# Prefetch buffers of the final residual pass: early fetch of the last batch's rows, a shifted buffer assignment for the other blocks, and output stores split over two queues

A Trainium2 kernel in Tile, reviewed for correctness before it was run.

## The reference

~~~python
import numpy as np
import jax
import jax.numpy as jnp
def _softmax(x, axis=-1):
    return jax.nn.softmax(x, axis=axis)
def _gelu(x):
    return jax.nn.gelu(x, approximate=True)
def _silu(x):
    return jax.nn.silu(x)
def _sigmoid(x):
    return jax.nn.sigmoid(x)
def _layernorm(x, axis=-1, eps=1e-05):
    m = jnp.mean(x, axis=axis, keepdims=True)
    v = jnp.var(x, axis=axis, keepdims=True)
    return (x - m) / jnp.sqrt(v + eps)
def _scatter_add(tgt, idx, src, axis=0):
    return tgt.at[idx].add(src)
def _segment_sum(src, seg, n):
    return jax.ops.segment_sum(src, seg, n)
kernel_name = 'mk_recurrent_d1_jaxref_r4_273680'
def setup_inputs(seed: int=0):
    np.random.seed(seed)
    _w = jnp.asarray
    def _L0_attn_setup():
        import jax, jax.numpy as jnp
        import numpy as np
        B, S, D, H, DOUT = (4, 512, 256, 4, 256)
        key = jax.random.key(seed)
        ks = jax.random.split(key, 11)
        x = jax.random.normal(ks[0], (B, S, D), dtype=jnp.float32)
        phase = jax.random.normal(ks[1], (H, D), dtype=jnp.float32) * 0.02
        sc = 1.0 / np.sqrt(D)
        Wq = jax.random.normal(ks[2], (D, H * D), dtype=jnp.float32) * sc
        bq = jnp.zeros((H * D,), dtype=jnp.float32)
        Wk = jax.random.normal(ks[3], (D, H * D), dtype=jnp.float32) * sc
        bk = jnp.zeros((H * D,), dtype=jnp.float32)
        Wv = jax.random.normal(ks[4], (D, H * D), dtype=jnp.float32) * sc
        bv = jnp.zeros((H * D,), dtype=jnp.float32)
        Wo = jax.random.normal(ks[5], (H * D, DOUT), dtype=jnp.float32) / np.sqrt(H * D)
        bo = jnp.zeros((DOUT,), dtype=jnp.float32)
        return {'x': x, 'phase': phase, 'Wq': Wq, 'bq': bq, 'Wk': Wk, 'bk': bk, 'Wv': Wv, 'bv': bv, 'Wo': Wo, 'bo': bo}
    _L0_attn_in = _L0_attn_setup()
    def _L0_ffn_setup():
        import jax, jax.numpy as jnp
        import numpy as np
        B, T, D, E, FF, K = (4, 256, 256, 8, 512, 2)
        SINKHORN_ITERS = 3
        def _sinkhorn(log_alpha, iters=SINKHORN_ITERS):
            for _ in range(iters):
                log_alpha = log_alpha - jax.nn.logsumexp(log_alpha, axis=-1, keepdims=True)
                log_alpha = log_alpha - jax.nn.logsumexp(log_alpha, axis=-2, keepdims=True)
            gates = jnp.exp(log_alpha)
            return gates / (jnp.sum(gates, axis=-1, keepdims=True) + 1e-08)
        key = jax.random.key(seed)
        ks = jax.random.split(key, 7)
        scale = 0.02
        return {'x': jax.random.normal(ks[0], (B, T, D), dtype=jnp.float32), 'router_w': jax.random.normal(ks[1], (E, D), dtype=jnp.float32) * scale, 'router_b': jnp.zeros((E,), dtype=jnp.float32), 'temperature': jnp.ones((1,), dtype=jnp.float32) * 0.5, 'wg': jax.random.normal(ks[2], (E, D, FF), dtype=jnp.float32) * scale, 'wp': jax.random.normal(ks[3], (E, D, FF), dtype=jnp.float32) * scale, 'wo': jax.random.normal(ks[4], (E, FF, D), dtype=jnp.float32) * scale}
    _L0_ffn_in = _L0_ffn_setup()
    _d = {'L0_attn_x': _L0_attn_in['x'], 'L0_attn_phase': _L0_attn_in['phase'], 'L0_attn_Wq': _L0_attn_in['Wq'], 'L0_attn_bq': _L0_attn_in['bq'], 'L0_attn_Wk': _L0_attn_in['Wk'], 'L0_attn_bk': _L0_attn_in['bk'], 'L0_attn_Wv': _L0_attn_in['Wv'], 'L0_attn_bv': _L0_attn_in['bv'], 'L0_attn_Wo': _L0_attn_in['Wo'], 'L0_attn_bo': _L0_attn_in['bo'], 'L0_ffn_router_w': _L0_ffn_in['router_w'], 'L0_ffn_router_b': _L0_ffn_in['router_b'], 'L0_ffn_temperature': _L0_ffn_in['temperature'], 'L0_ffn_wg': _L0_ffn_in['wg'], 'L0_ffn_wp': _L0_ffn_in['wp'], 'L0_ffn_wo': _L0_ffn_in['wo']}
    _x0 = _d['L0_attn_x']
    _d['L0_attn_x'] = jax.random.normal(jax.random.fold_in(jax.random.key(seed), 1), (8, 1024, 256), dtype=_x0.dtype)
    del _x0
    return _d
def reference(L0_attn_x, L0_attn_phase, L0_attn_Wq, L0_attn_bq, L0_attn_Wk, L0_attn_bk, L0_attn_Wv, L0_attn_bv, L0_attn_Wo, L0_attn_bo, L0_ffn_router_w, L0_ffn_router_b, L0_ffn_temperature, L0_ffn_wg, L0_ffn_wp, L0_ffn_wo):
    def _L0_attn_ref(x, phase, Wq, bq, Wk, bk, Wv, bv, Wo, bo):
        import jax, jax.numpy as jnp
        import numpy as np
        B, S, D, H, DOUT = (4, 512, 256, 4, 256)
        b, s, d = x.shape
        h = phase.shape[0]
        q = (x @ Wq + bq).reshape(b, s, h, d)
        k = (x @ Wk + bk).reshape(b, s, h, d)
        v = (x @ Wv + bv).reshape(b, s, h, d)
        c, sn = (jnp.cos(phase), jnp.sin(phase))
        qr, qi = (q * c, q * sn)
        kr, ki = (k * c, k * sn)
        scale = 1.0 / np.sqrt(d)
        scores = (jnp.einsum('bshd,bsgd->bshg', qr, kr) + jnp.einsum('bshd,bsgd->bshg', qi, ki)) * scale
        attn = jax.nn.softmax(scores, axis=-1)
        out = jnp.einsum('bshg,bsgd->bshd', attn, v)
        out = jnp.swapaxes(out, 1, 2).reshape(b, s, h * d)
        return out @ Wo + bo
    def _L0_ffn_ref(x, router_w, router_b, temperature, wg, wp, wo):
        import jax, jax.numpy as jnp
        import numpy as np
        B, T, D, E, FF, K = (4, 256, 256, 8, 512, 2)
        SINKHORN_ITERS = 3
        def _sinkhorn(log_alpha, iters=SINKHORN_ITERS):
            for _ in range(iters):
                log_alpha = log_alpha - jax.nn.logsumexp(log_alpha, axis=-1, keepdims=True)
                log_alpha = log_alpha - jax.nn.logsumexp(log_alpha, axis=-2, keepdims=True)
            gates = jnp.exp(log_alpha)
            return gates / (jnp.sum(gates, axis=-1, keepdims=True) + 1e-08)
        temp = jnp.maximum(temperature, 0.1)
        scores = (jnp.einsum('btd,ed->bte', x, router_w) + router_b) / temp
        gates = _sinkhorn(scores)
        topk_vals, topk_idx = jax.lax.top_k(gates, K)
        topk_gates = topk_vals / (jnp.sum(topk_vals, axis=-1, keepdims=True) + 1e-08)
        g = jax.nn.relu(jnp.einsum('btd,edf->btef', x, wg))
        p = jnp.einsum('btd,edf->btef', x, wp)
        all_out = jnp.einsum('btef,efd->bted', g * p, wo)
        gathered = jnp.take_along_axis(all_out, topk_idx[..., None], axis=2)
        expert_out = jnp.sum(gathered * topk_gates[..., None], axis=2)
        return x + expert_out
    x = L0_attn_x
    xn = _layernorm(x, axis=-1)
    s = _L0_attn_ref(xn, L0_attn_phase, L0_attn_Wq, L0_attn_bq, L0_attn_Wk, L0_attn_bk, L0_attn_Wv, L0_attn_bv, L0_attn_Wo, L0_attn_bo)
    g = _silu(_L0_ffn_ref(xn, L0_ffn_router_w, L0_ffn_router_b, L0_ffn_temperature, L0_ffn_wg, L0_ffn_wp, L0_ffn_wo))
    x = x + s * g
    return x
_drawn_inputs = setup_inputs
def setup_inputs(seed=0):
    import zlib
    import numpy as np
    out = dict(_drawn_inputs(seed))
    spreads = {'L0_attn_bq': (0.0, 0.363),
     'L0_attn_bk': (0.0, 0.357),
     'L0_attn_bv': (0.0, 0.1),
     'L0_attn_bo': (0.0, 0.1),
     'L0_ffn_router_b': (0.0, 0.8)}
    factors = {'L0_attn_phase': 8.0,
     'L0_ffn_router_w': 7.379,
     'L0_ffn_wg': 7.833,
     'L0_ffn_wp': 6.482,
     'L0_ffn_wo': 6.469}
    for name, (base, spread) in spreads.items():
        noise = np.random.default_rng([zlib.crc32(name.encode()), seed]).standard_normal(out[name].shape)
        drawn = base * np.exp(spread * noise) if base else spread * noise
        out[name] = jnp.asarray(drawn.astype(out[name].dtype))
    for name, factor in factors.items():
        out[name] = (out[name] * factor).astype(out[name].dtype)
    return out
~~~

## The kernel before

This version passed the check below.

Parts that the change does not touch are left out, as marked.

~~~python
import math
from contextlib import ExitStack, nullcontext
import concourse.bass as bass
import concourse.tile as tile
from concourse import bass_isa, mybir
from concourse._compat import with_exitstack
from concourse.masks import make_identity
F32 = mybir.dt.float32
AF = mybir.ActivationFunctionType
ALU = mybir.AluOpType
AX = mybir.AxisListType
PSUM = bass.MemoryType.PSUM
DRAM = bass.MemoryType.DRAM
P = 128
LN_EPS = 1e-05
GATE_EPS = 1e-08
SINKHORN_ITERS = 3
TWO_PI = 2.0 * math.pi
PI2_A = 6.28125
PI2_B = 0.0019350051879882812
PI2_C = TWO_PI - PI2_A - PI2_B
ROUND = 1.5 * 2.0**23
SIN_MAX = 3.1415925
# ... lines 24 to 44 left out
):
    nc = tc.nc
    B, S, D = x.shape
    H = phase.shape[0]
    E, _, FF = ffn_g.shape
    HD = H * D
    KD = D // P
    KF = FF // P
    R = HD // D
    J = P // R
    NT = S // P
    T = B * NT
    TB = 4
    HH = H * H
    NL = E + HH
    K = 2
    G = 256
    M = G // P
    N = (K * B * S) // G + E - 1
    SURE = N - 3
    pairs = [(0, 1), (2, 3), (0, 2), (1, 3), (0, 3), (1, 2)]
    LW = P // 4
    assert D == KD * P and KD == 2 and R == H == 4 and NT == 2 * TB and NL <= LW
    const = ctx.enter_context(tc.tile_pool(name="const", bufs=1))
    small = ctx.enter_context(tc.tile_pool(name="small", bufs=2))
    att = ctx.enter_context(tc.tile_pool(name="att", bufs=2))
    queries = ctx.enter_context(tc.tile_pool(name="queries", bufs=1))
    dram = ctx.enter_context(tc.tile_pool(name="dram", bufs=1, space=DRAM))
    ps_y = ctx.enter_context(tc.tile_pool(name="ps_y", bufs=2, space=PSUM))
    ps_gp = ctx.enter_context(tc.tile_pool(name="ps_gp", bufs=2, space=PSUM))
    ps_out = ctx.enter_context(tc.tile_pool(name="ps_out", bufs=2, space=PSUM))
    ps_tr = ctx.enter_context(tc.tile_pool(name="ps_tr", bufs=2, space=PSUM))
    def rows_of(a, b: int, first: int):
        return a[b * S + first * P : b * S + (first + TB) * P].rearrange(
            "(t p) d -> p t d", p=P
        )
    def block_of(a, blk: int):
        return a[blk * TB * P : (blk + 1) * TB * P].rearrange("(p t) d -> p (t d)", t=TB)
    ident = const.tile([P, P], F32, name="ident")
    column = const.tile([P, P], F32, name="column")
    nc.vector.memset(column[:, :1], 0.0)
    n = 1
    while n < P:
        nc.vector.tensor_scalar(column[:, n : 2 * n], column[:, :n], float(n), None, ALU.add)
        n *= 2
    partition = const.tile([P, J], F32, name="partition")
    nc.vector.transpose(partition, column[:, :J])
    for i in range(1, R):
        quarter = partition[i * J : (i + 1) * J]
        nc.vector.tensor_scalar(quarter, quarter, float(i * J), None, ALU.add)
    nc.vector.tensor_scalar(ident, column, partition[:, :1], None, ALU.is_equal)
    ones = const.tile([P, P], F32, name="ones")
    nc.vector.memset(ones, 1.0)
    eps = const.tile([P, 1], F32, name="eps")
    nc.vector.memset(eps, LN_EPS)
    rank = const.tile([P, E], F32, name="rank")
    for e in range(E):
        nc.vector.memset(rank[:, e : e + 1], float(E - e))
    itemp = const.tile([P, 1], F32, name="itemp")
    nc.scalar.dma_start(itemp, temperature.partition_broadcast(P))
    onerow = const.tile([P, J], F32, name="onerow")
# ... lines 106 to 109 left out
    w_qk = queries.tile([P, KD, 2, HD], F32, tag="w_qk", name="w_qk")
    for n, w in enumerate((wq, wk)):
        nc.scalar.dma_start(w_qk[:, :, n, :], w.rearrange("(k p) n -> p k n", p=P))
    mixrow = const.tile([P, len(pairs), D], F32, name="mixrow")
    lin = const.tile([P, KD, LW], F32, name="lin")
    nc.vector.memset(lin, 0.0)
    off = const.tile([P, NL], F32, name="off")
    w_vo = const.tile([P, KD, R, H * D], F32, name="w_vo")
    b_vo = const.tile([P, H, D], F32, name="b_vo")
    lg = const.tile([P, T, NL], F32, name="lg")
    PC = 8
    place = [
        const.tile([P, PC], mybir.dt.int32, name=f"place_{n}") for n in range(K * T // PC)
    ]
    owner = const.tile([1, N], mybir.dt.int32, name="owner")
    first_spare = const.tile([1, 1], mybir.dt.int32, name="first_spare")
    xT_d = dram.tile([B, P, NT, D], F32, name="xT_d")
    xn_d = dram.tile([B * S + G, D], F32, name="xn_d")
    z_d = dram.tile([B * S + G, D], F32, name="z_d")
    LE = 128
    LATE = 3
    KEPT = 3
    list_d = dram.tile([N * G, LE], F32, name="list_d")
    s_d = dram.tile([B * S, D], F32, name="s_d")
    def fetch_setup(pool):
        rows = pool.tile([4 * H * KD, P], F32, name="rows")
# ... lines 136 to 138 left out
        ))):
            nc.sync.dma_start(rows[n * n8 : (n + 1) * n8], v)
        rw = pool.tile([E, D], F32, name="rw")
        nc.sync.dma_start(rw, router_w)
        nc.sync.dma_start(off[:, :E], router_b.partition_broadcast(P))
        return rows, rw
    def setup_scores(pool, rows, rw):
        n8 = H * KD
        nc.vector.tensor_scalar_max(itemp, itemp, 0.1)
        nc.vector.reciprocal(itemp, itemp)
        pt = ps_tr.tile([P, 512], F32, tag="tr", name="ptr_rows")
        nc.tensor.transpose(pt[:, : 4 * n8], rows, ident[: 4 * n8, : 4 * n8])
        cols = const.tile([P, 4, H, KD], F32, name="cols")
        nc.vector.tensor_copy(cols.rearrange("p a h c -> p (a h c)"), pt[:, : 4 * n8])
        ph, bqT, bkT, bvT = (cols[:, n] for n in range(4))
        pt = ps_tr.tile([P, 512], F32, tag="tr", name="ptr_rw")
# ... lines 155 to 162 left out
        for name, turn in (("cos", 0.25), ("sin", 0.0)):
            n = pool.tile([P, H, KD], F32, name=f"turns_{name}")
            t = pool.tile([P, H, KD], F32, name=f"trig_{name}")
            if turn:
                nc.vector.tensor_scalar(n, ph, 1.0 / TWO_PI, turn, ALU.mult, ALU.add)
                nc.vector.tensor_scalar(n, n, ROUND, None, ALU.add)
            else:
                nc.vector.tensor_scalar(n, ph, 1.0 / TWO_PI, ROUND, ALU.mult, ALU.add)
            nc.vector.tensor_scalar(n, n, ROUND, None, ALU.subtract)
            nc.vector.scalar_tensor_tensor(t, n, -PI2_A, ph, ALU.mult, ALU.add)
            nc.vector.scalar_tensor_tensor(t, n, -PI2_B, t, ALU.mult, ALU.add)
            nc.vector.scalar_tensor_tensor(t, n, -PI2_C, t, ALU.mult, ALU.add)
            if turn:
                nc.vector.tensor_scalar(t, t, TWO_PI * turn, None, ALU.add)
            clipped = nc.vector.tensor_scalar(t, t, SIN_MAX, -SIN_MAX, ALU.min, ALU.max)
            nc.scalar.activation(t, t, AF.Sin)
            trig.append(t)
        newest["trig"] = clipped
        wT = [pool.tile([P, H, KD, D], F32, name=f"wT_{which}") for which in range(2)]
# ... lines 182 to 188 left out
        mix = pool.tile([P, KD, H, H], F32, name="mix")
        mbk = pool.tile([P, KD, H, H], F32, name="mbk")
        mbq = pool.tile([P, KD, H, H], F32, name="mbq")
        mbb = pool.tile([P, KD, H, H], F32, name="mbb")
        tmp = pool.tile([P, H, H], F32, name="mix_tmp")
        def first(a, c):
            return a[:, :, c].unsqueeze(2).to_broadcast([P, H, H])
        def second(a, c):
            return a[:, :, c].unsqueeze(1).to_broadcast([P, H, H])
        for c in range(KD):
            nc.vector.tensor_tensor(mix[:, c], first(cos, c), second(cos, c), ALU.mult)
            nc.vector.tensor_tensor(tmp, first(sin, c), second(sin, c), ALU.mult)
            nc.vector.tensor_tensor(mix[:, c], mix[:, c], tmp, ALU.add)
        for at in range(0, len(pairs), 2):
            pm = ps_y.tile([P, 512], F32, tag="y", name=f"pm_{at}")
            for n in range(2):
                h, g = pairs[at + n]
                for c in range(KD):
                    diag = pool.tile([P, P], F32, tag="diag", name="diag", bufs=4)
                    nc.vector.tensor_scalar(diag, ident, mix[:, c, h, g : g + 1], None, ALU.mult)
                    cs = n * D + c * P
                    nc.tensor.matmul(pm[:, cs : cs + P], ones, diag, start=True, stop=True)
            nc.scalar.copy(mixrow[:, at : at + 2].rearrange("p n d -> p (n d)"), pm)
        for c in range(KD):
            nc.vector.tensor_scalar(mix[:, c], mix[:, c], 1.0 / math.sqrt(D), None, ALU.mult)
            nc.vector.tensor_tensor(mbk[:, c], mix[:, c], second(bkT, c), ALU.mult)
            nc.vector.tensor_tensor(mbq[:, c], mix[:, c], first(bqT, c), ALU.mult)
            nc.vector.tensor_tensor(mbb[:, c], mbk[:, c], first(bqT, c), ALU.mult)
        pl = ps_tr.tile([P, 512], F32, tag="tr", name="pl_off")
        for c in range(KD):
# ... lines 219 to 226 left out
        lk = pool.tile([P, KD, H, H], F32, name="lk")
        for which, m in ((0, mbk), (1, mbq)):
            pl = ps_tr.tile([P, 512], F32, tag="tr", name=f"pl_lin_{which}")
            for k in range(KD):
                for a in range(H):
                    at = (k * H + a) * H
                    for c in range(KD):
                        nc.tensor.matmul(
                            pl[:, at : at + H],
                            wT[which][:, a, c, k * P : (k + 1) * P],
                            m[:, c, a] if which == 0 else m[:, c, :, a],
                            start=(c == 0),
                            stop=(c == KD - 1),
                        )
            flat = pl[:, : KD * HH]
            if which == 0:
                nc.vector.tensor_copy(lk.rearrange("p k h g -> p (k h g)"), flat)
            else:
                nc.vector.tensor_tensor(
                    lin[:, :, E:NL].rearrange("p k (h g) -> p k h g", h=H),
# ... lines 247 to 249 left out
                )
        return bvT
    def turned(wT, part, name):
        for h in range(H):
            pt = ps_tr.tile([P, 512], F32, tag="tr", name=f"ptr_{name}_{h}")
            for c in range(KD):
                for k in range(KD):
# ... lines 257 to 259 left out
                    )
            copy = nc.scalar.copy if h % 2 else nc.vector.tensor_copy
            copy(wT[:, h].rearrange("p c e -> p (c e)"), pt)
    def setup_values(bvT):
        w_v = att.tile([P, KD, HD], F32, tag="qk", name="w_v")
        with tc.issue_after(newest["rstd"].ins):
            nc.scalar.dma_start(w_v, wv.rearrange("(k p) n -> p k n", p=P))
        wvT = att.tile([P, H, KD, D], F32, tag="qk", name="wT_v")
        w_o = []
        for n in range(2):
            t = att.tile([P, R, D], F32, tag="u", name=f"w_o_{n}")
# ... lines 271 to 274 left out
        bo_all = att.tile([P, D], F32, tag="junk", name="bo_all")
        nc.gpsimd.dma_start(bo_all[:1], bo.unsqueeze(0))
        share = att.tile([P, D], F32, tag="junk", name="bo_share")
        nc.vector.memset(share[:1, :J], 1.0 / R)
        bvx = att.tile([P, H, KD, J], F32, tag="mixer", name="bvx")
# ... lines 280 to 282 left out
        for i in range(R):
            for k in range(KD):
                for half in range(2):
                    pw = ps_y.tile([P, 512], F32, tag="y", name=f"pw_{i}_{k}_{half}")
                    for gg in range(2):
                        g = half * 2 + gg
                        for c in range(KD):
# ... lines 290 to 295 left out
                            )
                    with tc.issue_after(newest["shares"].ins) if i >= R // 2 else nullcontext():
                        nc.scalar.copy(w_vo[:, k, i, half * 512 : (half + 1) * 512], pw)
                yield
        for half in range(2):
            pb = ps_y.tile([P, 512], F32, tag="y", name=f"pb_vo_{half}")
# ... lines 302 to 324 left out
    def fetch_rows(blk: int, pool, tag: str, bufs: int):
        b, first = blk * TB // NT, blk * TB % NT
        xt = x_tiles[blk] = pool.tile([P, TB, D], F32, tag=tag, name=f"x_{blk}", bufs=bufs)
        nc.sync.dma_start(xt, rows_of(x_rows, b, first))
    def prepare(blk: int, pool):
        b, first = blk * TB // NT, blk * TB % NT
        xt = x_tiles[blk]
        if blk < KEPT:
            xT = turned_rows[blk] = att.tile(
                [P, TB, KD, P], F32, tag="xTa", name=f"xTa_{blk}", bufs=KEPT
            )
        else:
            xT = pool.tile([P, TB, KD, P], F32, tag="xT", name=f"xT_{blk}", bufs=6)
        xT_tiles[blk] = xT
        stats = small.tile([P, TB, 6], F32, tag="stats", name=f"stats_{blk}")
        mv = small.tile([P, TB, 2], F32, tag="mv", name=f"mv_{blk}")
        rstd = small.tile([P, TB], F32, tag="rstd", name=f"rstd_{blk}")
        shift = small.tile([P, TB], F32, tag="shift", name=f"shift_{blk}")
        for t in range(TB):
            with tc.issue_after(newest["trig"].ins) if not blk else nullcontext():
                nc.vector.bn_stats(stats[:, t, :], xt[:, t, :])
            nc.vector.bn_aggr(mv[:, t, :], stats[:, t, :])
        norm = nc.scalar.activation(rstd, mv[:, :, 1], AF.Sqrt, bias=eps)
# ... lines 348 to 351 left out
        for t in range(0, TB, 2):
            pt = ps_tr.tile([P, 2, KD, P], F32, tag="tr", name=f"ptr_x_{blk}_{t}")
            for n in range(2):
                xn = xt[:, t + n, :]
                if n:
                    nc.scalar.activation(
                        xn, xn, AF.Identity, bias=shift[:, t + n : t + n + 1],
                        scale=rstd[:, t + n : t + n + 1],
                    )
                else:
                    nc.vector.tensor_scalar(
                        xn, xn, mv[:, t, 0:1], rstd[:, t : t + 1], ALU.subtract, ALU.mult
# ... lines 364 to 372 left out
        if blk >= KEPT:
            nc.gpsimd.dma_start(
                xT_d[b][:, first : first + TB], xT.rearrange("p t k c -> p t (k c)")
            )
        stored.append(
            nc.gpsimd.dma_start(block_of(xn_d, blk), xt.rearrange("p t d -> p (t d)"))
        )
    def linear(blk: int, pool):
        pl = ps_gp.tile([P, TB * P], F32, tag="gp", name=f"pl_{blk}")
# ... lines 382 to 391 left out
        lT = pool.tile([P, TB * P], F32, tag="lT", name=f"lT_{blk}", bufs=1)
        nc.scalar.copy(lT, pl)
        pt = ps_gp.tile([P, TB, 4, LW], F32, tag="gp", name=f"ptr_l_{blk}")
# ... lines 395 to 404 left out
    def route(pool, hot, entries):
        full = [P, T, E]
        four = [P, B, NT, E]
        def tmp(shape, name):
            return pool.tile(shape, F32, name=name)
        def per_tile(a):
            return a.unsqueeze(2).to_broadcast(full)
        def by_batch(a):
            return a.rearrange("p (b t) e -> p b t e", b=B)
        def by_expert(a):
            return a.rearrange("p (b t) e -> p b e t", b=B)
        def per_expert(a):
            return a.unsqueeze(2).to_broadcast(four)
        la, ex = tmp(full, "r_la"), tmp(full, "r_ex")
        rm, rs = tmp([P, T], "r_rm"), tmp([P, T], "r_rs")
        cm, cg, cs = tmp([P, B, E], "r_cm"), tmp([P, B, E], "r_cg"), tmp([P, B, E], "r_cs")
        def flat(a):
            return a.rearrange("p b e -> p (b e)")
        nc.vector.tensor_scalar(la, lg[:, :, :E], itemp, None, ALU.mult)
        share = ex
        nc.vector.tensor_reduce(rm, la, AX.X, ALU.max)
# ... lines 426 to 432 left out
        nc.vector.tensor_reduce(cm, by_expert(la), AX.X, ALU.max)
        nc.gpsimd.partition_all_reduce(flat(cg), flat(cm), P, bass_isa.ReduceOp.max)
        yield
        nc.vector.tensor_tensor(by_batch(la), by_batch(la), per_expert(cg), ALU.subtract)
        newest["shares"] = nc.scalar.activation(share, la, AF.Exp)
        yield
        for turn in range(SINKHORN_ITERS):
# ... lines 440 to 443 left out
            nc.vector.tensor_reduce(cm, by_expert(share), AX.X, ALU.add)
            newest["columns"] = nc.gpsimd.partition_all_reduce(
                flat(cs), flat(cm), P, bass_isa.ReduceOp.add
            )
# ... lines 448 to 478 left out
    def order(pool, hot, keep, placed):
        KT = K * T
        full = [P, E, KT]
        flags = hot.rearrange("p e k t -> p e (k t)")
        before = pool.tile(full, F32, name="o_before")
# ... lines 484 to 492 left out
        count = pool.tile([P, J], F32, name="o_count")
        nc.vector.memset(count, 0.0)
        nc.vector.tensor_copy(count[:, :E], before[:, :, KT - 1])
        turn = [pool.tile([P, J], F32, name=f"o_turn_{n}") for n in range(3)]
        nc.vector.transpose(turn[0], count)
        now, step = turn[0], 1
        while step < J:
            then = turn[1] if now is not turn[1] else turn[2]
            nc.vector.tensor_copy(then[:, :step], now[:, :step])
            nc.vector.tensor_tensor(
# ... lines 503 to 506 left out
        within = pool.tile([P, J], F32, name="o_within")
        nc.vector.transpose(within, turn[0])
        quarter = pool.tile([P, R, E], F32, name="o_quarter")
        sums = pool.tile([P, R, E], F32, name="o_sums")
# ... lines 511 to 514 left out
        pq = ps_gp.tile([P, R * E], F32, tag="gp", name="pq")
# ... lines 516 to 519 left out
        total, prior = pool.tile([P, E], F32, name="o_total"), pool.tile([P, E], F32, name="o_prior")
# ... lines 521 to 526 left out
        tiles = pool.tile([P, 4, E], F32, name="o_tiles")
        nc.vector.tensor_scalar(
            tiles[:, 0], total, 1.0 / G, 0.5 - 0.5 / G, ALU.mult, ALU.add
        )
        nc.vector.tensor_scalar(tiles[:, 0], tiles[:, 0], ROUND, None, ALU.add)
        nc.vector.tensor_scalar(tiles[:, 0], tiles[:, 0], ROUND, None, ALU.subtract)
        for n, step in enumerate((1, 2, 4)):
            nc.vector.tensor_copy(tiles[:, n + 1, :step], tiles[:, n, :step])
# ... lines 535 to 539 left out
        col = pool.tile([1, N], F32, name="o_col")
        past = pool.tile([1, N, E], F32, name="o_past")
# ... lines 542 to 547 left out
        nc.vector.tensor_reduce(col, past, AX.X, ALU.add)
        nc.vector.tensor_scalar(owner, col, float(E - 1), None, ALU.min)
        nc.vector.tensor_copy(first_spare, col[:, SURE : SURE + 1])
        base = pool.tile([P, E], F32, name="o_base")
# ... lines 552 to 557 left out
        row = pool.tile([P, KT], F32, name="o_row")
# ... lines 559 to 561 left out
    def pairs_of(entries):
        return entries[:, : K * T * 2].rearrange("p (k t c) -> p k t c", k=K, c=2)
    def scatter(entries, row):
        for n, piece in enumerate(place):
            with tc.issue_after(newest["dot"].ins) if n else nullcontext():
                nc.vector.tensor_copy(piece, row[:, n * PC : (n + 1) * PC])
            for c in range(PC):
                at = n * PC + c
                put = nc.gpsimd.indirect_dma_start(
                    list_d,
                    bass.IndirectOffsetOnAxis(ap=piece[:, c : c + 1], axis=0),
                    entries[:, at * 2 : at * 2 + LE],
                    None,
                )
                tc.declare_no_dep(put.ins, group="entries", reason="each row has one place")
                tc.add_to_no_dep_group("entries", put.ins)
            yield
    def score(tile_no: int, xT, t: int, sc):
        qk = att.tile([P, 2, H, D], F32, tag="qk", name=f"qk_{tile_no}")
        flat = qk.rearrange("p n h d -> p (n h d)")
        w = w_qk.rearrange("p k n c -> p k (n c)")
        for c in range(2 * HD // 512):
            cols = slice(c * 512, (c + 1) * 512)
            py = ps_y.tile([P, 512], F32, tag="y", name=f"py_{tile_no}_{c}")
# ... lines 586 to 595 left out
        def dot(h, g, k):
            junk = att.tile([P, D], F32, tag="junk", name="junk")
# ... lines 598 to 619 left out
        for n, k in enumerate(by_two):
            w = k.shape[1]
            kx = att.tile([P, 2, 2, D], F32, tag="kx", name=f"kx_{tile_no}_{n}")
# ... lines 623 to 634 left out
    def soften(sc):
        a = sc.rearrange("p t (h g) -> p (t h) g", h=H)
        full = [P, TB * H, H]
        m = small.tile([P, TB * H], F32, tag="scm", name="scm")
# ... lines 639 to 646 left out
    def value(tile_no: int, xT, t: int, sc, s_out):
        weigh = beside_experts[0]
        if not weigh:
            mixer = att.tile([P, H, H, J], F32, tag="mixer", name=f"mixer_{tile_no}")
# ... lines 651 to 657 left out
        u = att.tile([P, H * D], F32, tag="u", name=f"u_{tile_no}")
        for half in range(2):
            cols = slice(half * 512, (half + 1) * 512)
            pu = ps_tr.tile([P, 512], F32, tag="tr", name=f"pu_{tile_no}_{half}")
# ... lines 662 to 674 left out
        po = ps_out.tile([P, 512], F32, tag="out", name=f"po_s_{tile_no}")
        if weigh:
            w = att.tile([P, H, D], F32, tag="w", name=f"w_{tile_no}", bufs=1)
            for h in range(H):
                for g in range(H):
                    part, share = u[:, g * D : (g + 1) * D], sc[:, t, h * H + g : h * H + g + 1]
                    if g:
                        nc.vector.scalar_tensor_tensor(
                            w[:, h], part, share, w[:, h], ALU.mult, ALU.add
                        )
                    else:
                        nc.vector.tensor_scalar(w[:, h], part, share, None, ALU.mult)
            yield
            for h in reversed(range(H)):
                nc.tensor.matmul(
                    po[h * J : (h + 1) * J, :D], onerow, w[:, h], start=True, stop=True
                )
        else:
            for g in range(H):
                nc.tensor.matmul(
# ... lines 695 to 702 left out
    def fetch_turned(blk: int):
        b, first = blk * TB // NT, blk * TB % NT
        xT = turned_rows[blk] = att.tile([P, TB, KD, P], F32, tag="xTa", name=f"xTa_{blk}", bufs=KEPT)
        nc.sync.dma_start(
            xT.rearrange("p t k c -> p t (k c)"), xT_d[b][:, first : first + TB]
        )
    scored = {}
    def values_of(blk: int):
        b, first = blk * TB // NT, blk * TB % NT
        xT, sc = scored.pop(blk)
        s_out = att.tile([P, TB, D], F32, tag="s_out", name=f"s_out_{blk}")
        for t in range(TB):
            yield value(blk * TB + t, xT, t, sc, s_out)
        if b == B - 1:
            attended_rows[blk] = s_out
            return
        for h in range(H):
            nc.sync.dma_start(reshaped(s_d, blk, h), s_out[h * J : (h + 1) * J])
        if first + TB == NT:
            attended.add(b)
    def reshaped(a, blk: int, h: int):
        b, first = blk * TB // NT, blk * TB % NT
        rows = a[b * S : (b + 1) * S].rearrange(
            "(q t r j) d -> q j r t d", q=NT // TB, r=J, j=TB
        )
        return rows[divmod(h * NT // H + first // TB, TB)]
    def reshaped_rows(a, blk: int, h: int):
        b, first = blk * TB // NT, blk * TB % NT
        begin = b * S + (h * NT + first) * J
        return a[begin : begin + TB * J].rearrange("(t r) d -> r t d", r=J)
    def attention():
        last = T // TB
        pending = []
        for blk in range(last):
# ... lines 737 to 739 left out
            sc = small.tile([P, TB, HH], F32, tag="sc", name=f"sc_{blk}", bufs=4)
            behind = pending.pop(0) if pending and blk <= last - LATE else None
            for t in range(TB):
                yield from score(blk * TB + t, xT, t, sc)
                if behind is not None:
                    yield from next(behind)
            if behind is not None:
                next(behind, None)
            yield from soften(sc)
            scored[blk] = xT, sc
# ... lines 750 to 756 left out
    def fetch_entries(n: int):
        entry = ffn.tile([P, M, 2], F32, tag="entry", name=f"entry_{n}", bufs=6)
        nc.gpsimd.dma_start(
            entry, list_d.rearrange("(n p m) c -> n p m c", p=P, m=M)[n][:, :, :2]
        )
        listed[n] = entry
    def fetch_expert(n: int):
        with tc.issue_after(issued[-1].ins) if issued else nullcontext():
            own = nc.sync.value_load(owner[:1, n : n + 1], min_val=0, max_val=E - 1)
        entry = listed.pop(n)
        row = ffn.tile([P, M], mybir.dt.int32, tag="row", name=f"row_{n}", bufs=6)
        nc.gpsimd.tensor_copy(row, entry[:, :, 0])
        xg = ffn.tile([P, M, D], F32, tag="xg", name=f"xg_{n}", bufs=3)
        for m in range(M):
            nc.gpsimd.indirect_dma_start(
                xg[:, m],
                None,
                xn_d,
                bass.IndirectOffsetOnAxis(ap=row[:, m : m + 1], axis=0),
            )
        wg = wexp.tile([P, KD, FF], F32, tag="wg", name=f"wg_{n}")
        wp = wexp.tile([P, KD, FF], F32, tag="wp", name=f"wp_{n}")
        wd = wexp.tile([P, KF, D], F32, tag="wd", name=f"wd_{n}", bufs=3)
        for dst, src in ((wg, ffn_g), (wp, ffn_p), (wd, ffn_o)):
            issued.append(
                nc.sync.dma_start(
                    dst, src[bass.ds(own, 1)].rearrange("a (k p) f -> p (a k) f", p=P)
                )
            )
        fetched[n] = entry, row, xg, wg, wp, wd
    def expert(n: int):
        entry, row, xg, wg, wp, wd = fetched.pop(n)
        pt = ps_tr.tile([P, 512], F32, tag="tr", name=f"ptr_g_{n}")
        with tc.issue_after(before_experts.ins) if n < SURE else nullcontext():
            for k in range(KD):
                for m in range(M):
                    at = k * G + m * P
                    nc.tensor.transpose(pt[:, at : at + P], xg[:, m, k * P : (k + 1) * P], ident)
        xgT = ffn.tile([P, KD, G], F32, tag="xgT", name=f"xgT_{n}")
        nc.scalar.copy(xgT.rearrange("p k c -> p (k c)"), pt)
        hid = ffn.tile([P, KF, G], F32, tag="hid", name=f"hid_{n}")
        yield
        for ff in range(KF // 2):
            pg = ps_gp.tile([P, 2, G], F32, tag="gp", name="pg")
            pp = ps_gp.tile([P, 2, G], F32, tag="gp", name="pp")
# ... lines 802 to 816 left out
        def down():
            po = ps_out.tile([P, M, D], F32, tag="out", name=f"po_{n}")
# ... lines 819 to 825 left out
                        stop=(f == KF - 1),
                    )
                yield
            y = ffn.tile([P, M, D], F32, tag="y", name=f"y_{n}")
            for m in range(M):
                nc.scalar.mul(y[:, m], po[:, m], entry[:, m, 1:])
            for m in range(M):
                nc.gpsimd.indirect_dma_start(
                    z_d,
                    bass.IndirectOffsetOnAxis(ap=row[:, m : m + 1], axis=0),
                    y[:, m],
                    None,
                    compute_op=ALU.add,
                )
            yield
        late.append(down())
    late, issued, listed, fetched = [], [], {}, {}
    def experts(begin: int, end: int):
        fetch_entries(begin)
        fetch_entries(begin + 1)
        fetch_expert(begin)
        for n in range(begin, end):
            if n + 2 < end:
                fetch_entries(n + 2)
            if n + 1 < end:
                fetch_expert(n + 1)
            yield from expert(n)
            if n > begin:
                yield from late.pop(0)
        yield from late.pop(0)
    AHEAD, SUMS = 8, 9
    def fetch_other(blk: int):
        b, first = blk * TB // NT, blk * TB % NT
        slot, name = blk % AHEAD, f"fo_{blk}"
        if slot < 3:
            both = fin.tile([P, 2, TB, D], F32, tag="fo", name=name, bufs=3)
            xt, st = both[:, 0], both[:, 1]
        elif slot < 5:
            both = att.tile([P, 2, TB, D], F32, tag="qk", name=name)
            xt, st = both[:, 0], both[:, 1]
        elif slot < 6:
            xt, st = (att.tile([P, TB, D], F32, tag="kx", name=f"{name}_{n}") for n in range(2))
        else:
            if slot == 6:
                four = queries.tile([P, 2, 2, TB, D], F32, tag="w_qk", name=name)
                for n in range(2):
                    other[blk + n] = four[:, n, 0], four[:, n, 1]
            xt, st = other[blk]
        if b == B - 1:
            for h in range(H):
                nc.sync.dma_start(xt[h * J : (h + 1) * J], reshaped_rows(x_rows, blk, h))
        else:
            while b not in attended:
                run(att_gen, 1)
            nc.sync.dma_start(xt, rows_of(x_rows, b, first))
            nc.sync.dma_start(st.rearrange("p t d -> p (t d)"), block_of(s_d, blk))
        other[blk] = xt, st
    def fetch_sums(blk: int):
        pool, tag, bufs = (
            (wexp, "wg", 2), (wexp, "wp", 2), (ffn, "hid", 2),
            (wexp, "wg", 2), (wexp, "wp", 2), (ffn, "hid", 2),
            (wexp, "wd", 3), (wexp, "wd", 3), (wexp, "wd", 3),
        )[blk % SUMS]
        z = sums[blk] = pool.tile([P, TB, D], F32, tag=tag, name=f"fz_{blk}", bufs=bufs)
        if blk * TB // NT == B - 1:
            for h in range(H):
                nc.sync.dma_start(z[h * J : (h + 1) * J], reshaped(z_d, blk, h))
        else:
            nc.sync.dma_start(z.rearrange("p t d -> p (t d)"), block_of(z_d, blk))
    other, sums, attended_rows = {}, {}, {}
    def finish(blk: int):
        b, first = blk * TB // NT, blk * TB % NT
        z, (xt, st) = sums.pop(blk), other.pop(blk)
        if b == B - 1:
            while blk not in attended_rows:
                run(att_gen, 1)
            st = attended_rows[blk]
        nc.scalar.activation(z, z, AF.Silu)
        nc.vector.tensor_tensor(z, z, st, ALU.mult)
        nc.vector.tensor_tensor(z, z, xt, ALU.add)
        if b == B - 1:
            for h in range(H):
                nc.gpsimd.dma_start(reshaped_rows(out_rows, blk, h), z[h * J : (h + 1) * J])
        else:
            nc.gpsimd.dma_start(rows_of(out_rows, b, first), z)
    def run(gen, n=None):
        done = 0
        while (n is None or done < n) and next(gen, StopIteration) is not StopIteration:
            done += 1
    turned_rows, x_tiles, all_scored = {}, {}, []
    xT_tiles, newest, attended, stored, beside_experts = {}, {}, set(), [], [False]
    x_rows, out_rows = (a.rearrange("b s d -> (b s) d") for a in (x, out))
    att_gen = attention()
    blank = const.tile([P, D], F32, name="blank")
    nc.vector.memset(blank, 0.0)
    empty = const.tile([P, M, LE], F32, name="empty")
    nc.vector.memset(empty, 0.0)
    for m in range(M):
        nc.vector.tensor_scalar(
            empty[:, m, :1], partition[:, :1], float(M), float(B * S + m), ALU.mult, ALU.add
        )
    padding = const.tile([P, M], mybir.dt.int32, name="padding")
    nc.vector.tensor_copy(padding, empty[:, :, 0])
    ids = const.tile([P, T], F32, name="ids")
    nc.vector.tensor_copy(ids[:, :TB], column[:, :TB])
    n = TB
    while n < T:
        nc.vector.tensor_scalar(ids[:, n : 2 * n], ids[:, :n], float(n * P), None, ALU.add)
        n *= 2
    home = const.tile([P, 1], F32, name="home")
    for i in range(R):
        nc.vector.tensor_scalar(
            home[i * J : (i + 1) * J],
            partition[i * J : (i + 1) * J, :1],
            float(R * TB),
            float(i * TB - i * J * R * TB),
            ALU.mult,
            ALU.add,
        )
    nc.vector.tensor_scalar(ids, ids, home, None, ALU.add)
    below = const.tile([P, R], F32, name="below")
    nc.vector.memset(below, 0.0)
    for i in range(1, R):
        nc.vector.memset(below[i * J : (i + 1) * J, :i], 1.0)
    with tc.tile_pool(name="prep", bufs=2) as prep:
        with tc.tile_pool(name="setup", bufs=1) as setup:
# ... lines 952 to 959 left out
        with tc.tile_pool(name="tail", bufs=1) as tail:
# ... lines 961 to 969 left out
        with tc.issue_after(stored[-1].ins):
            nc.gpsimd.dma_start(
                list_d.rearrange("(n p m) c -> p n (m c)", p=P, m=M),
                empty.rearrange("p m c -> p (m c)").unsqueeze(1).to_broadcast([P, N, M * LE]),
            )
    copied = nc.sync.dma_start(z_d[: B * S], xn_d[: B * S])
    tc.add_to_no_dep_group("padding", copied.ins)
    nc.sync.dma_start(
        z_d[B * S :].rearrange("(p m) d -> p m d", m=M),
        blank.unsqueeze(1).to_broadcast([P, M, D]),
    )
    with tc.tile_pool(name="routing", bufs=1) as routing:
        hot = routing.tile([P, E, K, T], F32, name="hot")
        entries = routing.tile([P, K * T * 2 + LE], F32, name="entries")
        nc.vector.memset(entries, 0.0)
        for n in range(K):
            nc.vector.tensor_copy(pairs_of(entries)[:, n, :, 0], ids)
        keep = routing.tile([P, E, K * T], F32, name="keep")
        nc.vector.memset(keep, 1.0)
        nc.vector.memset(keep[:, :, :1], 0.0)
        values = setup_values(bvT)
        for n, _ in enumerate(route(routing, hot, entries)):
            if n > 2:
                run(values, 1)
        with tc.issue_after(newest["columns"].ins):
            for m in range(M):
                pad = nc.gpsimd.indirect_dma_start(
                    xn_d,
                    bass.IndirectOffsetOnAxis(ap=padding[:, m : m + 1], axis=0),
                    blank,
                    None,
                )
                tc.declare_no_dep(pad.ins, group="padding", reason="rows behind those copied")
                tc.add_to_no_dep_group("padding", pad.ins)
        placed = []
        run(order(routing, hot, keep, placed))
        run(values)
        put = scatter(entries, placed[0])
        next(put)
        run(att_gen, 32)
        for _ in put:
            run(att_gen, 15)
        run(att_gen, 13)
    before_experts = newest["score"]
    fin = ctx.enter_context(tc.tile_pool(name="fin", bufs=3))
    wexp = ctx.enter_context(tc.tile_pool(name="wexp", bufs=2))
    ffn = ctx.enter_context(tc.tile_pool(name="ffn", bufs=2))
    beside_experts[0] = True
    held = nc.values_load(first_spare[:1, :1], min_val=0, max_val=E)
    early = iter(range(AHEAD))
    for n, _ in enumerate(experts(0, SURE)):
        run(att_gen, 1 if n % 3 or all_scored else 2)
        if n in (96, 192, 288):
            with tc.issue_after(issued[-1].ins):
                fetch_other(next(early))
    while not all_scored:
        run(att_gen, 1)
    for blk in early:
        fetch_other(blk)
    with tc.If(held < E):
        issued.clear()
        run(experts(SURE, N))
    beside_experts[0] = False
    for blk in range(SUMS):
        fetch_sums(blk)
    for blk in range(T // TB):
        run(att_gen, 4)
        finish(blk)
        if blk + AHEAD < T // TB:
            fetch_other(blk + AHEAD)
        if blk + SUMS < T // TB:
            fetch_sums(blk + SUMS)
    run(att_gen)
_INS = [
    "L0_attn_x", "L0_attn_phase", "L0_attn_Wq", "L0_attn_bq", "L0_attn_Wk", "L0_attn_bk",
    "L0_attn_Wv", "L0_attn_bv", "L0_attn_Wo", "L0_attn_bo", "L0_ffn_router_w", "L0_ffn_router_b",
    "L0_ffn_temperature", "L0_ffn_wg", "L0_ffn_wp", "L0_ffn_wo",
]
_OUTS = [((8, 1024, 256), "float32")]
def kernel(**inputs):
    import numpy as _np
    import concourse.bacc as _bacc
    import concourse.tile as _tile
    from concourse import mybir as _mybir
    from concourse.bass_utils import run_bass_kernel_spmd as _run
    nc = _bacc.Bacc("TRN2", target_bir_lowering=False, num_devices=1)
    arrays, args = {}, []
    for name in _INS:
        a = _np.ascontiguousarray(inputs[name])
        arrays[f"in_{name}_dram"] = a
        args.append(
            nc.dram_tensor(
                f"in_{name}_dram", a.shape, _mybir.dt.from_np(a.dtype), kind="ExternalInput"
            ).ap()
        )
    for i, (shape, dtype) in enumerate(_OUTS):
        dt = _mybir.dt.from_np(_np.dtype(dtype))
        args.append(nc.dram_tensor(f"out_{i}_dram", shape, dt, kind="ExternalOutput").ap())
    with _tile.TileContext(nc) as tc:
        recurrent_kernel(tc, *args)
    r = _run(nc, [arrays], core_ids=[0])
    return r.results[0]["out_0_dram"]
~~~

## The change

The last batch's two row blocks need only `x` from DRAM, because their attention result stays on chip. One `fo` tile can therefore hold both, and it is fetched first, beside the experts. The other fourteen blocks rotate through the remaining seven prefetch places, with lookahead and loop bounds adjusted to match. The last batch's stores alternate between the sync and gpsimd queues to shorten the tail.

~~~diff
--- before.py
+++ after.py
@@ -855,9 +855,19 @@
         yield from late.pop(0)
     AHEAD, SUMS = 8, 9
     def fetch_other(blk: int):
         b, first = blk * TB // NT, blk * TB % NT
-        slot, name = blk % AHEAD, f"fo_{blk}"
+        if b == B - 1:
+            if first == 0:
+                both = fin.tile([P, 2, TB, D], F32, tag="fo", name=f"fo_{blk}", bufs=3)
+                for n in range(2):
+                    other[blk + n] = both[:, n], None
+            for h in range(H):
+                nc.sync.dma_start(
+                    other[blk][0][h * J : (h + 1) * J], reshaped_rows(x_rows, blk, h)
+                )
+            return
+        slot, name = (blk + 1) % AHEAD, f"fo_{blk}"
         if slot < 3:
             both = fin.tile([P, 2, TB, D], F32, tag="fo", name=name, bufs=3)
             xt, st = both[:, 0], both[:, 1]
         elif slot < 5:
@@ -870,16 +880,12 @@
                 four = queries.tile([P, 2, 2, TB, D], F32, tag="w_qk", name=name)
                 for n in range(2):
                     other[blk + n] = four[:, n, 0], four[:, n, 1]
             xt, st = other[blk]
-        if b == B - 1:
-            for h in range(H):
-                nc.sync.dma_start(xt[h * J : (h + 1) * J], reshaped_rows(x_rows, blk, h))
-        else:
-            while b not in attended:
-                run(att_gen, 1)
-            nc.sync.dma_start(xt, rows_of(x_rows, b, first))
-            nc.sync.dma_start(st.rearrange("p t d -> p (t d)"), block_of(s_d, blk))
+        while b not in attended:
+            run(att_gen, 1)
+        nc.sync.dma_start(xt, rows_of(x_rows, b, first))
+        nc.sync.dma_start(st.rearrange("p t d -> p (t d)"), block_of(s_d, blk))
         other[blk] = xt, st
     def fetch_sums(blk: int):
         pool, tag, bufs = (
             (wexp, "wg", 2), (wexp, "wp", 2), (ffn, "hid", 2),
@@ -904,9 +910,10 @@
         nc.vector.tensor_tensor(z, z, st, ALU.mult)
         nc.vector.tensor_tensor(z, z, xt, ALU.add)
         if b == B - 1:
             for h in range(H):
-                nc.gpsimd.dma_start(reshaped_rows(out_rows, blk, h), z[h * J : (h + 1) * J])
+                queue = nc.gpsimd if h % 2 else nc.sync
+                queue.dma_start(reshaped_rows(out_rows, blk, h), z[h * J : (h + 1) * J])
         else:
             nc.gpsimd.dma_start(rows_of(out_rows, b, first), z)
     def run(gen, n=None):
         done = 0
@@ -1015,14 +1022,16 @@
     wexp = ctx.enter_context(tc.tile_pool(name="wexp", bufs=2))
     ffn = ctx.enter_context(tc.tile_pool(name="ffn", bufs=2))
     beside_experts[0] = True
     held = nc.values_load(first_spare[:1, :1], min_val=0, max_val=E)
-    early = iter(range(AHEAD))
+    early = iter(range(AHEAD - 1))
+    last_two = range(T // TB - 2, T // TB)
     for n, _ in enumerate(experts(0, SURE)):
         run(att_gen, 1 if n % 3 or all_scored else 2)
         if n in (96, 192, 288):
             with tc.issue_after(issued[-1].ins):
-                fetch_other(next(early))
+                for blk in last_two if n == 96 else (next(early),):
+                    fetch_other(blk)
     while not all_scored:
         run(att_gen, 1)
     for blk in early:
         fetch_other(blk)
@@ -1034,10 +1043,10 @@
         fetch_sums(blk)
     for blk in range(T // TB):
         run(att_gen, 4)
         finish(blk)
-        if blk + AHEAD < T // TB:
-            fetch_other(blk + AHEAD)
+        if AHEAD - 1 + blk < last_two[0]:
+            fetch_other(AHEAD - 1 + blk)
         if blk + SUMS < T // TB:
             fetch_sums(blk + SUMS)
     run(att_gen)
 _INS = [
~~~

## The check

The check is the build for the chip, then a run in the instruction-level simulator with its race detector on. The run must end, and the outputs must be finite and agree with the reference within bounds. The ways it can end:

A. it passes
B. a data race: two accesses to the same memory (SBUF, PSUM or DRAM) that nothing orders, a PSUM bank conflict among them
C. a semaphore race: a wait that different increments can meet, or an increment or clear that is not ordered with a wait and can change what the wait sees
D. deadlock or hang: instructions wait on each other for ever, whether the build finds the cycle, the simulator stops, or the run times out
E. NaN or inf turns up in an output or on the way
F. wrong values: finite, but they differ from the reference by more than the check allows
G. a read of memory that was never written or still holds another tile's data, or an access out of bounds
H. the build refuses the kernel: no space, an operand or instruction that the hardware rules do not allow, or a check of the builder such as low-precision accumulation
I. the chip stops the program with an error

## The review, before the run

Sizes: B=8, NT=8, TB=4 and T=64 give 16 blocks. Batch B-1 is blocks 14 and 15. AHEAD=8, `early` covers 0..6, `last_two` is 14, 15, and the tail loop fetches block 7+blk while that is below 14.

**Block-to-buffer map (least trusted).** The new rule is `slot, name = (blk + 1) % AHEAD, f"fo_{blk}"`.
- Early round: blocks 0, 1 get slots 1, 2 (`fo`); blocks 2, 3 get 3, 4 (`qk`); block 4 gets 5 (`kx`); blocks 5, 6 get 6, 7 (`w_qk`). This is sound.
- Second round: blocks 7, 8, 9 get slots 0, 1, 2, all `fo`; 10, 11 get `qk`; 12 gets `kx`; 13 gets (13+1) % 8 = 6.

Seven places rotate, but the modulus is still eight, so the second round is shifted by one. Two consequences follow.

1. Block 13 enters `if slot == 6:` and allocates `four`. The loop `other[blk + n] = four[:, n, 0], four[:, n, 1]` then sets `other[13]` and `other[14]`.
   - `other[14]` already held `both[:, 0], None`, filled at n == 96 by the `last_two` fetch, and that entry is lost.
   - `fetch_other(14)` is never called again, because the tail bound is `AHEAD - 1 + blk < last_two[0]`. Nothing writes `four[:, 1]` of this tile.
   - `finish(14)` pops `other[14]` and takes `st` from `attended_rows[14]`. It then runs `nc.vector.tensor_tensor(z, z, xt, ALU.add)` with `xt = four[:, 1, 0]`.
   - `w_qk` has one slot (`queries`, bufs=1). The previous `four` (blocks 5 and 6) occupied the same bytes, and block 6's `x` and `s` lie in that half.
   - The read therefore touches bytes the current tile never wrote and that belong to the earlier tile. The simulator refuses such a read. Unrefused, it would add batch 3's rows to batch 7's output.
   - The old code was safe: blk % 8 = 6 occurred only for blocks 6 and 14, and the partners 7 and 15 were fetched later by their own calls.

2. `fo` has three slots. The `last_two` tile holds one until `finish(15)`. Blocks 7 and 8 take those freed by blocks 0 and 1.
   - Block 9 is requested after `finish(2)` but must wait for `finish(7)`.
   - `finish(3)` to `finish(7)` use blocks and sums requested earlier and do not depend on block 9's load.
   - The `s_d` stores from attention also use the sync queue. They do not depend on block 9, so ready work can go ahead of it. This is a stall, not a cycle, provided a free slot is taken rather than a fixed rotation.

**Other reuse.**
- `qk`: blocks 10 and 11 follow `finish(2)` and `finish(3)`, which free the two slots.
- `kx`: block 12's two tiles follow `finish(4)`.
- `w_qk`: block 13 is requested after `finish(6)`, when the first `four` is dead.
- Scoring is finished before `qk`, `kx` or `w_qk` is taken, because of `while not all_scored`. The three fetches beside the experts (`last_two`, 0, 1) use only `fin`.

**Last-batch tile.** Block 14 has first = 56 % 8 = 0, so the tile is created there. Block 15 uses `both[:, 1]`, filled by four 32-partition loads covering all 128 partitions. `finish(15)` is right. The `None` is never used, since `finish` replaces `st` when `b == B - 1`.

**`attended` loop.** Every remaining caller has b < 7, and `values_of` adds b for those, so it ends. Block 13 (b = 6) is now asked for one trip later than before.

**Output stores.** The split over `nc.sync` and `nc.gpsimd` writes disjoint DRAM rows from disjoint partitions of a finished `z`. Tile waits for the DVE add, and the shared queue adds no ordering need.

**Sums, PSUM, shapes.** `fetch_sums` is unchanged. No bank, matmul flag or dtype is touched. Every `fo` tile keeps the shape [P, 2, TB, D], so space is unchanged.

Chances: A 3%, B 2%, C 1%, D 6%, E 3%, F 6%, G 76%, H 2%, I 1%.

Forecast: G.

## The result

The version read memory that it had not written, or went out of bounds.

~~~text
RuntimeError: Attempt to read data for sbuf tensor fo_13_13484 (id: 2404) accessed memory that's potentially conflicting with
  - fo_5_12954 (line 880, id: 2337)
~~~

## The repair

A later version passed the same check. Against the failing version:

~~~diff
--- before.py
+++ after.py
@@ -847,34 +847,34 @@
         for n in range(begin, end):
             if n + 2 < end:
                 fetch_entries(n + 2)
             if n + 1 < end:
                 fetch_expert(n + 1)
             yield from expert(n)
             if n > begin:
                 yield from late.pop(0)
         yield from late.pop(0)
-    AHEAD, SUMS = 8, 9
+    AHEAD, SUMS = 7, 9
     def fetch_other(blk: int):
         b, first = blk * TB // NT, blk * TB % NT
         if b == B - 1:
             if first == 0:
-                both = fin.tile([P, 2, TB, D], F32, tag="fo", name=f"fo_{blk}", bufs=3)
+                both = fin.tile([P, 2, TB, D], F32, tag="fl", name=f"fo_{blk}", bufs=1)
                 for n in range(2):
                     other[blk + n] = both[:, n], None
             for h in range(H):
                 nc.sync.dma_start(
                     other[blk][0][h * J : (h + 1) * J], reshaped_rows(x_rows, blk, h)
                 )
             return
-        slot, name = (blk + 1) % AHEAD, f"fo_{blk}"
+        slot, name = blk % AHEAD + 1, f"fo_{blk}"
         if slot < 3:
-            both = fin.tile([P, 2, TB, D], F32, tag="fo", name=name, bufs=3)
+            both = fin.tile([P, 2, TB, D], F32, tag="fo", name=name, bufs=2)
             xt, st = both[:, 0], both[:, 1]
         elif slot < 5:
             both = att.tile([P, 2, TB, D], F32, tag="qk", name=name)
             xt, st = both[:, 0], both[:, 1]
         elif slot < 6:
             xt, st = (att.tile([P, TB, D], F32, tag="kx", name=f"{name}_{n}") for n in range(2))
         else:
             if slot == 6:
                 four = queries.tile([P, 2, 2, TB, D], F32, tag="w_qk", name=name)
@@ -1017,19 +1017,19 @@
         for _ in put:
             run(att_gen, 15)
         run(att_gen, 13)
     before_experts = newest["score"]
     fin = ctx.enter_context(tc.tile_pool(name="fin", bufs=3))
     wexp = ctx.enter_context(tc.tile_pool(name="wexp", bufs=2))
     ffn = ctx.enter_context(tc.tile_pool(name="ffn", bufs=2))
     beside_experts[0] = True
     held = nc.values_load(first_spare[:1, :1], min_val=0, max_val=E)
-    early = iter(range(AHEAD - 1))
+    early = iter(range(AHEAD))
     last_two = range(T // TB - 2, T // TB)
     for n, _ in enumerate(experts(0, SURE)):
         run(att_gen, 1 if n % 3 or all_scored else 2)
         if n in (96, 192, 288):
             with tc.issue_after(issued[-1].ins):
                 for blk in last_two if n == 96 else (next(early),):
                     fetch_other(blk)
     while not all_scored:
         run(att_gen, 1)
@@ -1038,20 +1038,20 @@
     with tc.If(held < E):
         issued.clear()
         run(experts(SURE, N))
     beside_experts[0] = False
     for blk in range(SUMS):
         fetch_sums(blk)
     for blk in range(T // TB):
         run(att_gen, 4)
         finish(blk)
-        if AHEAD - 1 + blk < last_two[0]:
-            fetch_other(AHEAD - 1 + blk)
+        if blk + AHEAD < last_two[0]:
+            fetch_other(blk + AHEAD)
         if blk + SUMS < T // TB:
             fetch_sums(blk + SUMS)
     run(att_gen)
 _INS = [
     "L0_attn_x", "L0_attn_phase", "L0_attn_Wq", "L0_attn_bq", "L0_attn_Wk", "L0_attn_bk",
     "L0_attn_Wv", "L0_attn_bv", "L0_attn_Wo", "L0_attn_bo", "L0_ffn_router_w", "L0_ffn_router_b",
     "L0_ffn_temperature", "L0_ffn_wg", "L0_ffn_wp", "L0_ffn_wo",
 ]
 _OUTS = [((8, 1024, 256), "float32")]
~~~

## Which parts matter

Each of these was run through the same check:

- only the part of the repair at lines 856 to 856 (from `AHEAD, SUMS = 8, 9`) of the failing version: passed the check
- only the part of the repair at lines 861 to 861 (from `both = fin.tile([P, 2, TB, D], F32, tag="fo", name=f"fo_{blk}", bufs=3`) of the failing version: was refused by the build ("ValueError: Not enough space for pool "ffn" with 22.375 kb per partition, max_allocated=0 in MemoryType.SB. There was 14.875 kb per partition left /   Pool allocated at kernel.py:1023 /   line 1078, in kernel: recurrent_kernel(tc, *args)")
- only the part of the repair at lines 869 to 871 (from `slot, name = (blk + 1) % AHEAD, f"fo_{blk}"`) of the failing version: was refused by the build ("AssertionError: In a pool, same tags must have the same bufs, align_bytes and offset, but bufs 2 != 3 or align_bytes 32 != 32 or offset None != None for fo /   line 1078, in kernel: recurrent_kernel(tc, *args) /   line 1033, in recurrent_kernel: fetch_other(blk)")
- only the part of the repair at lines 1026 to 1026 (from `early = iter(range(AHEAD - 1))`) of the failing version: read memory that it had not written, or went out of bounds, as before

## Why

With B=8, NT=8, TB=4 and T=64 there are 16 row blocks, and blocks 14 and 15 are the last batch. The change took them out of the rotation and put them in one `fo` tile. Seven places were left for blocks 0 to 13, but the modulus stayed at `AHEAD` = 8 in `slot, name = (blk + 1) % AHEAD, f"fo_{blk}"`.

Order of events:

1. At n == 96, `fetch_other(14)` sets `other[14]` and `other[15]` to the halves of the `fo` tile. Eight loads then fill both halves.
2. Blocks 0 to 6 get slots 1 to 7. Block 5 has slot 6, so it allocates `four` under the name fo_5. Block 6 (slot 7) loads into its second half.
3. The tail fetches block 7 + blk after `finish(blk)`. Blocks 7 to 13 get slots 0 to 6, one lower than their counterparts in the first round.
4. Block 13 has slot (13+1) % 8 = 6 and allocates a new `four`, fo_13, in the only `w_qk` slot, over fo_5. Its loop `other[blk + n] = four[:, n, 0], four[:, n, 1]` also replaces `other[14]`.
5. Block 13's two loads write only `four[:, 0]`. No later call fetches block 14, because the tail stops at `last_two[0]` = 14.
6. `finish(14)` takes `xt = four[:, 1, 0]` and reads it in `nc.vector.tensor_tensor(z, z, xt, ALU.add)`. Those bytes of fo_13 were never written and still belong to fo_5.

The message names exactly this pair, fo_13 read and fo_5 conflicting. It does not print the reading line. The only other readers of fo_13 are in `finish(13)`, and the half they read was written.

The line of the repair that removes the fault is `AHEAD, SUMS = 7, 9`; alone it passed. The old slot formula then gives block 5 slot 6 and block 6 slot 0. In the second round block 12 gets slot 6 and block 13 gets slot 0. Block 12's `four` sets `other[12]` and `other[13]`, and block 13's own call then replaces `other[13]` with an `fo` tile it fills. `other[14]` is never touched, so the right rows are read. This is a cure and does not merely quiet the check. It is untidy: blocks 6 and 13 go to `fo`, the second half of each `four` stays idle, and only six of blocks 0 to 13 are fetched before the tail.

The remaining lines make the map exact. `slot, name = blk % AHEAD + 1, f"fo_{blk}"` sends blocks 0 to 6 and 7 to 13 alike to slots 1 to 7, so block 12 allocates and block 13 uses the second half. `range(AHEAD)` and `blk + AHEAD` keep the bounds at 7 now that the constant is 7. The early range alone, with `AHEAD` still 8, failed as before.

The `fl` tag with `bufs=1` and `fo` with `bufs=2` separate the long-lived tile from the rotating ones. They are not needed against this fault. Each half of that pair was refused alone: a fourth 8 KiB tile left `ffn` without room, and two `bufs` values met under one tag. The second refusal leaves the new slot formula untested by itself. The tail-bound line alone was not run, nor was the full repair without the `fl` split.

The runs do not settle whether block 9's wait for an `fo` slot in the failing version cost time.

## On a chip

By the code, it would do harm. Nothing but block 6's loads filled that half of the `w_qk` slot in the final pass, so block 14 of the output (batch 7, rows 0 to 127, 256 to 383, 512 to 639 and 768 to 895, by `reshaped_rows`) would get `x` rows of batch 3 added in place of its own, with finite values. This was not run on a chip.

## The review in hindsight

The review found the fault and chose the right letter. The deciding step was to work the new formula through both rounds and see that "Seven places rotate, but the modulus is still eight, so the second round is shifted by one." It then asked what else slot 6 does. The paired assignment `other[blk + n]` reaches block 14 when blk is 13, and the tail bound `AHEAD - 1 + blk < last_two[0]` means no later call repairs the entry. It followed the lost entry to its reader in `finish(14)` and to the earlier occupant of the single `w_qk` slot, which are the two tiles the tool printed.

Its second consequence, the `fo` slot shortage for block 9, was rightly judged a stall. The run with `AHEAD, SUMS = 7, 9` alone, which passed, supports that kind of judgement, since there too the last-batch tile keeps one of three `fo` slots while other blocks wait for the rest. No real flaw shows.

## What to carry to other kernels

When a change takes members out of a rotation of buffers, recount the places and check that the modulus equals the new count. Write out the map for the second round as well as the first. Where one call fills table entries for a neighbour as well as itself, check for each such call that the neighbour's own fetch still follows and that the entry is not already in use. A single-slot tile reused this way holds the previous tile's bytes wherever the new round does not write.
